# A change to a kernel

A Trainium2 kernel in raw Bass. Each change is traced through the code before it is run; then its result is given, and at the end why.

## The inputs

The reference program's inputs, by name, type and shape:

~~~text
x: float32 [8, 256, 288]
cond_1152: float32 [8, 288]
L0_cond_qkv_w: float32 [288, 864]
L0_cond_qkv_b: float32 [864]
L0_cond_proj_w: float32 [288, 288]
L0_cond_proj_b: float32 [288]
L0_cond_fc1_w: float32 [288, 1152]
L0_cond_fc1_b: float32 [1152]
L0_cond_fc2_w: float32 [1152, 288]
L0_cond_fc2_b: float32 [288]
L0_cond_ada_w: float32 [288, 1728]
L0_cond_ada_b: float32 [1728]
L1_cond_g1: float32 [1]
L1_cond_g2: float32 [1]
L1_cond_qkv_w: float32 [864, 288]
L1_cond_qkv_b: float32 [864]
L1_cond_qg: float32 [1]
L1_cond_kg: float32 [1]
L1_cond_proj_w: float32 [288, 288]
L1_cond_proj_b: float32 [288]
L1_cond_fc1_w: float32 [1152, 288]
L1_cond_fc1_b: float32 [1152]
L1_cond_fc2_w: float32 [288, 1152]
L1_cond_fc2_b: float32 [288]
L1_cond_ada_w: float32 [1728, 288]
L1_cond_ada_b: float32 [1728]
~~~

## The kernel

This version passes the check below. Parts that the changes do not touch are left out, as marked.

~~~python
from contextlib import ExitStack
import numpy as np
import concourse.bass as bass
from concourse import mybir
F32 = mybir.dt.float32
F32R = mybir.dt.float32r
U32 = mybir.dt.uint32
I32 = mybir.dt.int32
ALU = mybir.AluOpType
ACT = mybir.ActivationFunctionType
AX = mybir.AxisListType
P = 128
NB = 8
FREE = 2
TOK = 256
NT = TOK // P
D = 288
H = 16
DH = D // H
F = 4 * D
NM = F // P
REM = D - 2 * P
KREM = 3 * REM + 2
BH = 7
BLK = BH * DH
TAILH = H - 2 * BH
TAIL = BLK - TAILH * DH
KSUM = 96
GH = 4
# ... lines 30 to 35 stand in the diff
ADA_KIND = 2 * P + 3 * REM
# ... lines 37 to 39 left out
LN_SET = "natural_log_exp_and_others"
BANK_MAX, BANK_ST, BANK_AV, BANK_A, BANK_C = (0, 1), (2, 3), 4, (5, 6), 7
BANK_F1, BANK_F2 = (0, 1, 2), (3, 4)
def wait(eng, sem, value):
    if isinstance(value, int) and value <= 0:
        return
    eng.wait_ge(sem, value)
def held(eng, value):
    return value if isinstance(value, int) else eng.to_reg(value)
class Batch:
    def __init__(self, layer, pair, offset):
        self.pair, self.par = pair + offset // 2, offset % 2
        self.first = isinstance(self.pair, int) and self.pair == 0 and self.par == 0
        b = self.pair * 2 + self.par
        self.n = b + layer * NB
        self.qa = b + 2 * layer * NB
# ... lines 56 to 63 stand in the diff
            step(k, i)
    for i in (5, 6, 7, 8):
        step(0, i)
def mlp_steps(eng, step):
# ... lines 68 to 71 left out
            step(k, i)
# ... lines 73 to 79 stand in the diff
    with ExitStack() as ctx:
        sb = lambda name, shape, dt=F32: ctx.enter_context(nc.sbuf_tensor(name, shape, dt))
        sem = lambda name: ctx.enter_context(nc.semaphore(name))
        x_sb = sb("x_sb", [P, NB // 2, 2, NT, D])
        ident = sb("ident", [P, P])
        sumsel = sb("sumsel", [P, P])
        mask_x = sb("mask_x", [P, 1])
# ... lines 87 to 94 stand in the diff
        s_c = sb("s_c", [P, 3, NB])
        wqkv = sb("wqkv", [P, 5, 3 * D], F32R)
        wproj = sb("wproj", [P, 2, NG, D], F32R)
        waits = sb("waits", [P, 1])
# ... lines 99 to 109 left out
        stack = big[:, :, :, :].rearrange("p a b (h t) -> p a b h t", h=H)
# ... lines 111 to 113 left out
        with ExitStack() as at:
# ... lines 115 to 122 left out
            qk_hi = sa("qk_hi", [P, 3, 2, TOK], F32R)
            qk_lo = sa("qk_lo", [P, 3, 2, TOK], F32R)
            v_sb = sa("v_sb", [P, 2, NT, H, 32])
            mx = sa("mx", [P, NT, H])
            negmax = sa("negmax", [8, 2, TOK], F32R)
            mx_tok = sa("mx_tok", [P, NGT])
            negmax_tok = sa("negmax_tok", [P, NGT], F32R)
            o_sb = sa("o_sb", [P, 2, TOK])
# ... lines 131 to 138 stand in the diff
            b2 = sm("b2", [P, D])
            g_y = sm("g_y", [P, 2, 3, TOK])
            g_hi = sm("g_hi", [P, 2, NM, TOK], F32R)
            g_lo = sm("g_lo", [P, 2, NM, TOK], F32R)
        with ExitStack() as ad:
            sd = lambda name, shape, dt=F32: ad.enter_context(nc.sbuf_tensor(name, shape, dt))
            stage_again = sd("stage_again", [P, 2, F])
# ... lines 146 to 151 stand in the diff
        v_rows = sq[:, :].rearrange("p (t d) -> p t d", t=NT)
        v_group = v_sb[:, :, :, :, :].rearrange("p a t h e -> p a (t h) e")
        v_dram = nc.dram_tensor("v_scratch", (2, TOK, D), F32, kind="Internal").ap()
        ps = ctx.enter_context(nc.psum_tensor("ps", [P, 8, 512], F32))
# ... lines 156 to 164 left out
        zeroed = sem("zeroed")
        bn_done, stats_done, var_done, rstd_done = sem("bn_done"), sem("stats_done"), sem("var_done"), sem("rstd_done")
        z_done, zt_ps, y_done = sem("z_done"), sem("zt_ps"), sem("y_done")
        hs_hi, hs_rem, hs_lo = sem("hs_hi"), sem("hs_rem"), sem("hs_lo")
        qk_ps, row_done, v_ps, v_done = sem("qk_ps"), sem("row_done"), sem("v_ps"), sem("v_done")
# ... lines 170 to 172 left out
        qkt_ps, qky_done, qkhi_done, qklo_done = sem("qkt_ps"), sem("qky_done"), sem("qkhi_done"), sem("qklo_done")
        stack_in = [sem("stack_in0"), sem("stack_in1")]
        max_ps, max_done, maxt_ps, negmax_done = sem("max_ps"), sem("max_done"), sem("maxt_ps"), sem("negmax_done")
        maxrow_in = [sem("maxrow_in0"), sem("maxrow_in1")]
        st_ps, exp_done, av_ps, o_done = sem("st_ps"), sem("exp_done"), sem("av_ps"), sem("o_done")
        sum_ps, ln_done, recip_done = sem("sum_ps"), sem("ln_done"), sem("recip_done")
        oy_done, ohi_done, olo_done = sem("oy_done"), sem("ohi_done"), sem("olo_done")
        proj_ps, res_done, x_att = sem("proj_ps"), sem("res_done"), sem("x_att")
# ... lines 181 to 202 left out
        def chunk_end(layer, phase):
# ... lines 204 to 210 stand in the diff
            return B.qa if phase == 0 else B.qm
        block = ctx.enter_context(nc.Block())
        @block.sync
        def _(sp):
# ... lines 215 to 222 left out
            def load_gate(B, phase):
                if phase == 0:
                    if isinstance(B.b, int) and B.b < 2:
                        wait(sp, f2g_done, NT * (NB * B.layer - 1 + B.b) if B.layer else 0)
                    else:
                        wait(sp, res_done, (B.n - 1) * NT)
                elif isinstance(B.b, int) and B.b < 2:
                    sp.wait_ge(res_done, NT * (NB * (B.layer + 1) - 1 + B.b))
                else:
                    wait(sp, f2g_done, (B.n - 1) * NT)
# ... lines 233 to 265 stand in the diff
            def max_row_tok(B):
                sp.wait_ge(negmax_done, B.n * 2 + 2)
                for half in range(2):
                    sp.dma_start(stack[KSUM:KSUM + 1, B.par, 0, 8 * half:8 * half + 8, :].bitcast(F32),
# ... lines 270 to 302 stand in the diff
                    if i >= 0:
                        f = Batch(layer, k, i)
                        load_gate(f, 1)
# ... lines 306 to 349 left out
        def _(pool):
# ... lines 351 to 367 left out
            def h_lo(B, phase):
                q = q_of(B, phase)
                pool.wait_ge(hs_hi, q + 1)
                pool.tensor_tensor(hs[:, B.par, 3:5, :], y[:, 0:2, :], hs[:, B.par, 0:2, :].bitcast(F32),
                                   ALU.subtract).then_inc(hs_lo, 1)
# ... lines 373 to 385 left out
            def qk_low(B, unit):
                rows = BLK
                pool.wait_ge(qkhi_done, B.n * 3 + (unit + 1))
                pool.tensor_tensor(qk_lo[0:rows, unit, :, :], qk_y[0:rows, unit, :, :],
# ... lines 390 to 396 stand in the diff
                xt = x_sb[:, B.pair, B.par, t, :]
# ... lines 398 to 423 stand in the diff
                par = (B.par + j) % 2
# ... lines 425 to 430 left out
            def mlp(layer):
                def step(k, i):
# ... lines 433 to 441 stand in the diff
                        g_low(e, 1)
# ... lines 443 to 464 left out
        def _(act):
# ... lines 466 to 484 left out
            def qk_out(B, t, side):
                act.wait_ge(qk_ps, B.n * 4 + (2 * t + side + 1))
                if t == 0 and side == 0:
                    wait(act, qkt_ps, B.n * 3)
                bank = BANK_A[side]
                act.activation(qk_row[:, t, side * D:(side + 1) * D], ps[:, bank, 0:D], ACT.Copy
                               ).then_inc(row_done, 1)
            def squares(B, t):
                m = B.n - NB
                act.wait_ge(row_done, B.n * 4 + (2 * t + 2))
                wait(act, ss_done, m * NT + t)
                act.activation(sq[:, :], qk_row[:, t, :], ACT.Square).then_inc(sq_done, 1)
            def heads_out(B, unit):
# ... lines 498 to 500 left out
                if unit < 2:
                    act.activation(qk_y[0:rows, unit, :, :].rearrange("p a t -> p (a t)"), ps[0:rows, bank, :],
                                   ACT.Copy, scale=qk_gain[0:rows, B.layer, unit:unit + 1]).then_inc(qky_done, 1)
                else:
                    act.activation(qk_y[0:rows, 2, 0, :], ps[0:rows, bank, 0:TOK], ACT.Copy,
                                   scale=qk_gain[0:rows, B.layer, 0:1])
                    act.activation(qk_y[0:rows, 2, 1, :], ps[0:rows, bank, TOK:2 * TOK], ACT.Copy,
                                   scale=qk_gain[0:rows, B.layer, 1:2]).then_inc(qky_done, 1)
# ... lines 509 to 515 stand in the diff
                for half in range(2):
                    wait(act, maxrow_in[half], B.n * 16)
                act.activation(negmax_tok[:, :], mx_tok[:, :], ACT.Copy, scale=-1.0).then_inc(negmax_done, 2)
            def exps_tok(B, e):
                act.wait_ge(st_ps, B.n * H + 2 * e + 2)
                wait(act, av_ps, B.n * NG + (e // 2 - 1))
                act.activation(prob[:, e % 4 * 2:e % 4 * 2 + 2, 0, :],
                               ps[:, BANK_ST[e % 2], :].rearrange("p (a t) -> p a t", a=2), ACT.Exp
                               ).then_inc(exp_done, 2)
            def exps(B, h):
                act.wait_ge(st_ps, B.n * H + (h + 1))
                g = h // GH
                wait(act, av_ps, B.n * NG + (g - 1))
                act.activation(prob[:, h % (2 * GH), :, :].rearrange("p a t -> p (a t)"),
                               ps[:, BANK_ST[h % 2], :], ACT.Exp).then_inc(exp_done, 1)
            def o_copy(B, g):
                act.wait_ge(av_ps, B.n * NG + (g + 1))
                wait(act, oy_done, B.n * NG + (g - 1))
                act.activation(o_sb[:, g % 2, :], ps[:, BANK_AV, 0:TOK], ACT.Copy).then_inc(o_done, 1)
            def reciprocals(B, g):
                act.wait_ge(sum_ps, B.n * NG + (g + 1))
                wait(act, recip_done, B.n * NG + g)
                act.activation(lnsum[:, :], ps[:, BANK_C, 0:TOK], ACT.Ln).then_inc(ln_done, 1)
                act.wait_ge(ln_done, B.n * NG + (g + 1))
                wait(act, oy_done, B.n * NG + (g - 1))
# ... lines 541 to 585 stand in the diff
                act.wait_ge(f1_ps, B.n * NM + (m + 1))
                if m % 3 == 0:
                    wait(act, glo_done, B.n * 3 + (j - 1))
                func = ACT.Gelu if B.layer == 0 else ACT.Gelu_apprx_tanh
                act.activation(g_y[:, (B.par + j) % 2, m % 3, :], ps[:, BANK_F1[m % 3], 0:TOK], func
                               ).then_inc(gelu_done, 1)
# ... lines 592 to 605 stand in the diff
            act.activation(c_e[:, :, :], c_t[:, :, :], ACT.Exp, scale=-1.0).then_inc(c_chain, 1)
# ... lines 607 to 618 left out
        def _(dve):
# ... lines 620 to 656 left out
                        ins.then_inc(z_done, 1)
# ... lines 658 to 663 stand in the diff
                dve.scalar_tensor_tensor(out=rem, in0=rem.bitcast(F32), scalar=mask_x[:, 0:1], in1=y[:, 2, :],
                                         op0=ALU.mult, op1=ALU.add).then_inc(hs_rem, 1)
            def v_out(B, t):
                dve.wait_ge(v_ps, B.n * NT + (t + 1))
                wait(dve, av_ps, B.n * NG - NG if isinstance(B.n, int) else B.n * NG + (-NG))
# ... lines 669 to 715 left out
            def head_max(B, h):
                dve.wait_ge(max_ps, B.n * H + (h + 1))
                if h == 0:
                    wait(dve, maxt_ps, (B.n - NB) * 2)
                dve.tensor_reduce(mx[:, :, h], ps[:, BANK_MAX[h % 2], :].rearrange("p (a t) -> p a t", a=NT),
                                  AX.X, ALU.max).then_inc(max_done, 1)
            def group_max(B, e):
                dve.wait_ge(max_ps, B.n * H + 2 * e + 2)
                if e == 0:
                    wait(dve, negmax_done, B.n * 2)
                g = token_group(e // 2, e % 2, 0)
                dve.tensor_reduce(mx_tok[:, g:g + GH], ps[:, BANK_MAX[e % 2], :].rearrange("p (a t) -> p a t", a=GH),
                                  AX.X, ALU.max).then_inc(max_done, 2)
            def divide(B, g):
                G = B.n * NG
                dve.wait_ge(recip_done, G + (g + 1))
                wait(dve, olo_done, G + (g - 1))
# ... lines 733 to 740 stand in the diff
                    dve.wait_ge(gate_in[B.par], gate_count(B, 0))
                if B.layer == 1 and isinstance(B.b, int) and B.b == 0:
                    dve.wait_ge(x_mlp, NT * NB)
                dve.wait_ge(x_att, B.n * NT + (t + 1 - NT + FREE))
# ... lines 745 to 782 stand in the diff
                if j == 0:
                    wait(dve, f2_ps, B.n * NT - NT if isinstance(B.n, int) else B.n * NT + (-NT))
                par = (B.par + j) % 2
                dve.tensor_copy(g_hi[:, B.par, 3 * j:3 * j + 3, :], g_y[:, par, :, :]).then_inc(ghi_done, 1)
            def bias_gate(B, t):
# ... lines 788 to 794 left out
                dve.tensor_tensor(res[:, t, :], ps[:, BANK_F2[t], 0:D], b2[:, :], ALU.add).then_inc(f2b_done, 1)
                dve.wait_ge(f2b_done, B.n * NT + (t + 1))
                dve.tensor_tensor(res[:, t, :], res[:, t, :], gate[:, B.par, :], ALU.mult).then_inc(f2g_done, 1)
            def mlp(layer):
                def step(k, i):
                    d, e, f = Batch(layer, k, i + 2), Batch(layer, k, i + 1), Batch(layer, k, i)
# ... lines 801 to 811 stand in the diff
# ... lines 812 to 865 left out
        def _(pe):
# ... lines 867 to 874 stand in the diff
                        ins = pe.transpose(ps[:, BANK_A[0], blk * TOK + t * P:blk * TOK + (t + 1) * P],
                                           z[:, t, blk * P:(blk + 1) * P], ident[:, :])
# ... lines 877 to 887 left out
            def qk(B, t, part):
                n = B.n
# ... lines 890 to 900 stand in the diff
                if unit == 0:
                    if B.layer == 0:
                        pe.wait_ge(row_done, n * 4 + 4)
# ... lines 904 to 946 left out
            def prob_v_tok(B, u):
# ... lines 948 to 951 left out
                for half in range(2):
                    e = 2 * u + half
                    p4 = prob[:, e % 4 * 2:e % 4 * 2 + 2, 0, :]
                    for c in range(GH):
                        ins = pe.matmul(ps[32 * c:32 * c + 32, BANK_AV, half:TOK:2],
# ... lines 957 to 970 stand in the diff
                    pe.wait_ge(maxrow_in[h // 8], B.n * 16 + 16)
                wait(pe, exp_done, B.n * H + (h - 1))
                q, k = stack[0:KSUM + 1, B.par, 0, h, :], stack[0:KSUM + 1, B.par, 1, h, :]
# ... lines 974 to 988 left out
            def spread_sums(B, g):
                pe.wait_ge(o_done, B.n * NG + (g + 1))
                pe.matmul(ps[:, BANK_C, 0:TOK], sumsel[:, :], o_sb[:, g % 2, :], start=True, stop=True).then_inc(sum_ps, 1)
            def project(B, t):
# ... lines 993 to 1066 stand in the diff
                    pe.wait_ge(hs_rem, B.qm + 1)
                    pe.wait_ge(hs_lo, B.qm + 1)
                wait(pe, gelu_done, B.n * NM + (m - 2))
# ... lines 1070 to 1075 left out
            def fc2(B, t):
# ... lines 1077 to 1080 left out
                tok, n = slice(t * P, (t + 1) * P), 0
# ... lines 1082 to 1086 left out
                ins.then_inc(f2_ps, 1)
# ... lines 1088 to 1100 stand in the diff
                        for m in range(5, NM):
# ... lines 1102 to 1135 left out
def kernel(**inputs):
# ... lines 1137 to 1140 left out
    def blocks(w):
        t = np.zeros((P, 3, w.shape[1]), f32)
        t[:, 0], t[:, 1] = w[0:P], w[P:2 * P]
# ... lines 1144 to 1150 stand in the diff
    ada_cols = np.array(ada_cols + list(range(2 * D, 3 * D)) + list(range(5 * D, 6 * D)))
    ins = {"x": np.ascontiguousarray(a["x"])}
    ada_b = np.zeros((NB, 2, ADA), f32)
    for layer in range(2):
# ... lines 1155 to 1160 left out
        wproj = np.zeros((P, NG, D), f32)
# ... lines 1162 to 1164 left out
        wproj[DH, 0] = g("proj_b")
# ... lines 1166 to 1193 left out
~~~

## The check

Each version is built for the chip and then run in the instruction-level simulator with its race detector on. The run must end, and the outputs must be finite and agree with the reference within bounds. A version can fail by a data race, a semaphore race, a deadlock, NaN or inf, wrong values, a read of memory that it has not written, or a refusal by the build. The simulator fills memory that was never written with NaN and refuses most reads of bytes that still belong to an earlier tile. The race detector takes semaphore waits and drains, with what follows from them, as order. Queue order serves between TensorE's matmuls and transposes, except in the row-tile case below; on another engine it does not order a compute instruction's write after an earlier compute instruction's read, whatever the distance. It also counts as data races, when nothing orders them, two engines on one PSUM bank and 32-partition quadrant, reads included; two matmuls from different row tiles of one tiling mode into one bank and quadrant; and two Pool instructions in which different Q7 cores both read or both write the same 16 partitions, the cores being counted from each operand's start partition. A wait on an engine's compute instruction covers its earlier compute instructions. Most reads of SBUF or PSUM bytes last written under another tensor's name are refused, padding included.

## Change 1, to the kernel above

~~~diff
--- before.py
+++ after.py
@@ -30,6 +30,7 @@
 NG = H // GH
 SLOTS = 16
 TG = TOK // 32
+STACK_DMAS = 12
 NGT = TOK // TG
 MROW = 3 * DH
 BIG = 2.0 ** 100
@@ -56,8 +57,26 @@
         self.qm = b + (2 * layer + 1) * NB
         self.layer = layer
         self.b = b
+NORM = (1, 1)
+Z_T = (8, 5)
+SPLIT_H = (12, 9)
+QK = ((0, 2), (0, 2))
+HEADS_T = (4, 10)
+V = (10, 7)
+PROJECT = ((0, 2), (9, 13))
+PROB_V, GROUP_PACE = (3, 5), (2, 4)
+O_COPY, SUMS, RECIP, DIVIDE = 1, 2, 3, 4
+def groups_at(layer, st, s, after):
+    got = []
+    for g in range(NG):
+        at = PROB_V[layer] + GROUP_PACE[layer] * g + after
+        if at == s and st.has_c:
+            got.append((st.c, g))
+        if at == s + SLOTS and st.has_t:
+            got.append((st.t, g))
+    return got
 def attention_steps(eng, step):
-    for i in (-2, -1, 0):
+    for i in (-3, -2, -1, 0):
         step(0, i)
     with eng.Fori(0, 2) as k:
         for i in (1, 2):
@@ -73,7 +92,12 @@
     for i in (6, 7):
         step(0, i)
 def max_heads(s):
-    return [h for h in range(H) if 3 + h * 13 // H == s]
+    return [h for h in range(H) if 4 + h * 12 // H == s]
+class Stages:
+    def __init__(self, layer, k, i):
+        self.n, self.a, self.b, self.c, self.t = (Batch(layer, k, i + o) for o in (3, 2, 1, 0, -1))
+        self.has_n, self.has_a, self.has_b = i + 3 <= 7, 0 <= i + 2 <= 7, 0 <= i + 1 <= 7
+        self.has_c, self.has_t = 0 <= i <= 7, i >= 1
 def token_group(u, half, c):
     return 16 * half + GH * u + c
 def build(nc, A, out):
@@ -87,8 +111,6 @@
         mask_w = sb("mask_w", [P, 1])
         gains = sb("gains", [P, 4])
         qk_gain = sb("qk_gain", [P, 2, 2])
-        apart = sb("apart", [TG, 2, TOK])
-        apart_r = sb("apart_r", [TG, 2, TOK], F32R)
         neg_half = sb("neg_half", [P, NT])
         floor = sb("floor", [P, 2, NT])
         mod = sb("mod", [P, 2, 4, 3, NB // 2, 2])
@@ -131,8 +153,8 @@
             lnsum = sa("lnsum", [P, TOK])
             recip = sa("recip", [P, 2, TOK])
             o_y = sa("o_y", [P, 2, TOK])
-            o_hi = sa("o_hi", [P, NG, TOK], F32R)
-            o_lo = sa("o_lo", [P, NG, TOK], F32R)
+            o_hi = sa("o_hi", [P, 2, NG, TOK], F32R)
+            o_lo = sa("o_lo", [P, 2, NG, TOK], F32R)
         with ExitStack() as ml:
             sm = lambda name, shape, dt=F32: ml.enter_context(nc.sbuf_tensor(name, shape, dt))
             stage = sm("stage", [P, 2, F])
@@ -146,6 +168,8 @@
             ada_w = sd("ada_w", [P, 3, ADA])
             ada_row = sd("ada_row", [NB, ADA])
             ada_b = sd("ada_b", [NB, 2, ADA])
+            apart = sd("apart", [TG, 2, TOK])
+            apart_r = sd("apart_r", [TG, 2, TOK], F32R)
             c_e = sd("c_e", [P, 3, NB])
             c_t = sd("c_t", [P, 3, NB])
         by_group = lambda rows, par, side, g: big[0:rows, par, side, g::NGT]
@@ -204,7 +228,7 @@
             return chunk_base(layer, phase) + (4 if phase == 0 else 6)
         def stack_count(B, back):
             use = B.pair + 4 * B.layer + (1 if B.par or not back else 0)
-            return use * (18 * 16)
+            return use * (STACK_DMAS * 16)
         def gate_count(B, phase):
             return (B.pair + (4 * (2 * B.layer + phase) + 1)) * 16
         def q_of(B, phase):
@@ -233,33 +257,41 @@
                 sp.dma_start(gate[:, B.par, :],
                              gates_view[B.layer, B.pair, B.par, phase, :].partition_broadcast(P)
                              ).then_inc(gate_in[B.par], 16)
-            def stack_block(B, blk, free):
-                heads = slice(BH * blk, BH * blk + (BH if blk < 2 else TAILH))
-                if blk < 2:
-                    parts = [(0, 0, blk, 0), (1, 1, blk, 0)]
-                else:
-                    parts = [(0, 2, 0, TAIL), (1, 2, 1, TAIL)]
-                for side, unit, half, first in parts:
-                    made = held(sp, B.n * 3 + (unit + 1))
-                    if side == 0:
-                        wait(sp, st_ps, free)
-                    sp.wait_ge(qkhi_done, made)
-                    hi = qk_hi[first:BLK, unit, half, :].bitcast(F32)
-                    lo = qk_lo[first:BLK, unit, half, :].bitcast(F32)
-                    order = (hi, hi, lo) if side == 0 else (hi, lo, hi)
-                    for r, part in enumerate(order):
-                        if part is lo:
-                            sp.wait_ge(qklo_done, made)
-                        sp.dma_start(stack[DH * r:DH * r + DH, B.par, side, heads, :].bitcast(F32), part
-                                     ).then_inc(stack_in[B.par], 16)
+            def stack_rows(B, side, free):
+                made = held(sp, B.n * 3 + (side + 1))
+                if side == 0:
+                    wait(sp, st_ps, free)
+                sp.wait_ge(qkhi_done, made)
+                hi = qk_hi[0:BLK, side, :, :].rearrange("p a t -> p (a t)").bitcast(F32)
+                lo = qk_lo[0:BLK, side, :, :].rearrange("p a t -> p (a t)").bitcast(F32)
+                for r, part in zip((0, 1, 2) if side == 0 else (0, 2, 1), (hi, hi, lo)):
+                    if part is lo:
+                        sp.wait_ge(qklo_done, made)
+                    to = stack[DH * r:DH * r + DH, B.par, side, 0:2 * BH, :].rearrange("d (h a) t -> d h (a t)", a=2)
+                    sp.dma_start(to.bitcast(F32), part).then_inc(stack_in[B.par], 16)
+            def stack_tail(B, free):
+                made = held(sp, B.n * 3 + 3)
+                wait(sp, st_ps, free)
+                sp.wait_ge(qkhi_done, made)
+                hi = qk_hi[TAIL:BLK, 2, :, :].bitcast(F32)
+                lo = qk_lo[TAIL:BLK, 2, :, :].bitcast(F32)
+                to = lambda r, side: stack[DH * r:DH * r + DH, B.par, side, 2 * BH:H, :].bitcast(F32)
+                sp.dma_start(to(0, 0), hi[:, 0, :]).then_inc(stack_in[B.par], 16)
+                sp.dma_start(to(0, 1), hi[:, 1, :]).then_inc(stack_in[B.par], 16)
+                sp.dma_start(to(1, 0), hi[:, 0, :]).then_inc(stack_in[B.par], 16)
+                sp.dma_start(to(2, 1), hi[:, 1, :]).then_inc(stack_in[B.par], 16)
+                sp.wait_ge(qklo_done, made)
+                sp.dma_start(to(2, 0), lo[:, 0, :]).then_inc(stack_in[B.par], 16)
+                sp.dma_start(to(1, 1), lo[:, 1, :]).then_inc(stack_in[B.par], 16)
             def max_row(B, half):
                 sp.wait_ge(negmax_done, B.n * 2 + (half + 1))
                 sp.dma_start(stack[KSUM:KSUM + 1, B.par, 0, 8 * half:8 * half + 8, :].bitcast(F32),
                              negmax[:, half, :].bitcast(F32)).then_inc(maxrow_in[half], 16)
-            def v_scatter(B):
+            def v_to_dram(B):
                 sp.wait_ge(v_done, (B.n + 1) * NT)
                 sp.dma_start(v_dram[B.par].rearrange("(t p) d -> p t d", t=NT), v_rows[:, :, :]
                              ).then_inc(vrow_out, 16)
+            def v_to_groups(B):
                 sp.wait_ge(vrow_out, (B.n + 1) * 16)
                 sp.dma_start(v_group[:, B.par, :, 0:DH],
                              v_dram[B.par].rearrange("(j g) (h d) -> h j g d", j=TG, h=H)).then_inc(v_in[B.par], 16)
@@ -270,33 +302,24 @@
                                  negmax_tok[64 * half:64 * half + 64, :].bitcast(F32)).then_inc(maxrow_in[half], 16)
             def attention(layer):
                 def step(k, i):
-                    a, b, c = Batch(layer, k, i + 2), Batch(layer, k, i + 1), Batch(layer, k, i)
-                    has_a, has_b, has_c = i + 2 <= 7, 0 <= i + 1 <= 7, 0 <= i <= 7
-                    if has_c:
-                        load_gate(c, 0)
-                    if layer == 0:
-                        if has_b:
-                            v_scatter(b)
-                        if has_a:
-                            if i == -2:
-                                sp.wait_ge(zeroed, 6)
-                            for blk in range(3):
-                                stack_block(a, blk, c.n * H + H if has_c else 0)
-                        if has_b:
-                            max_row_tok(b)
-                        return
-                    if has_a:
+                    st = Stages(layer, k, i)
+                    if layer == 1 and st.has_c:
+                        max_row(st.c, 1)
+                    if st.has_c:
+                        load_gate(st.c, 0)
+                    if layer == 1 and st.has_b:
+                        max_row(st.b, 0)
+                    if st.has_a:
                         if i == -2:
                             sp.wait_ge(zeroed, 6 if layer == 0 else 10)
-                        stack_block(a, 0, c.n * H + BH if has_c else 0)
-                    if has_b:
-                        max_row(b, 0)
-                    if has_a:
-                        stack_block(a, 1, c.n * H + 2 * BH if has_c else 0)
-                    if has_b:
-                        max_row(b, 1)
-                    if has_a:
-                        stack_block(a, 2, c.n * H + H if has_c else 0)
+                        full = H if layer == 0 else 2 * BH
+                        stack_rows(st.a, 0, st.c.n * H + full if st.has_c else 0)
+                        stack_rows(st.a, 1, 0)
+                        stack_tail(st.a, st.c.n * H + H if st.has_c else 0)
+                    if layer == 0 and st.has_b:
+                        v_to_dram(st.b)
+                        max_row_tok(st.b)
+                        v_to_groups(st.b)
                 attention_steps(sp, step)
             def mlp(layer):
                 def step(k, i):
@@ -390,7 +413,7 @@
                                    qk_hi[0:rows, unit, :, :].bitcast(F32), ALU.subtract).then_inc(qklo_done, 1)
             def o_low(B, g):
                 pool.wait_ge(ohi_done, B.n * NG + (g + 1))
-                pool.tensor_tensor(o_lo[:, g, :], o_y[:, g % 2, :], o_hi[:, g, :].bitcast(F32),
+                pool.tensor_tensor(o_lo[:, B.par, g, :], o_y[:, g % 2, :], o_hi[:, B.par, g, :].bitcast(F32),
                                    ALU.subtract).then_inc(olo_done, 1)
             def add_attention(B, t):
                 pool.wait_ge(res_done, B.n * NT + (t + 1))
@@ -398,26 +421,20 @@
                 pool.tensor_tensor(xt, xt, res[:, t, :], ALU.add).then_inc(x_att, 1)
             def attention(layer):
                 def step(k, i):
-                    a, c, t_ = Batch(layer, k, i + 2), Batch(layer, k, i), Batch(layer, k, i - 1)
-                    has_a, has_c, has_t = i + 2 <= 7, 0 <= i <= 7, i >= 1
+                    st = Stages(layer, k, i)
                     for s in range(SLOTS):
-                        if has_a and s == 0:
-                            norm_scale(a, 0)
-                        if has_t and s == 2:
-                            o_low(t_, 3)
-                        if has_a and s == 4:
-                            h_lo(a, 0)
-                        if has_t and s in (5, 6):
-                            add_attention(t_, s - 5)
-                        if has_c and s in (7, 11, 15):
-                            o_low(c, (s - 7) // 4)
-                        if has_a and layer == 0 and s in (10, 11, 12):
-                            qk_low(a, s - 10)
-                        if has_a and layer == 1:
-                            if s in (9, 10):
-                                qk_norm(a, s - 9)
-                            if s in (12, 13, 14):
-                                qk_low(a, s - 12)
+                        for g in groups_at(layer, st, s, DIVIDE):
+                            o_low(*g)
+                        if st.has_n and s == NORM[layer] + 1:
+                            norm_scale(st.n, 0)
+                        if st.has_n and s == SPLIT_H[layer]:
+                            h_lo(st.n, 0)
+                        if st.has_t and s - 2 in PROJECT[layer]:
+                            add_attention(st.t, PROJECT[layer].index(s - 2))
+                        if st.has_a and layer == 1 and s in (7, 8):
+                            qk_norm(st.a, s - 7)
+                        if st.has_a and HEADS_T[layer] + 2 <= s < HEADS_T[layer] + 5:
+                            qk_low(st.a, s - HEADS_T[layer] - 2)
                 attention_steps(pool, step)
             def g_low(B, j):
                 pool.wait_ge(ghi_done, B.n * 3 + (j + 1))
@@ -433,9 +450,10 @@
                     d, e, f = Batch(layer, k, i + 2), Batch(layer, k, i + 1), Batch(layer, k, i)
                     if i + 2 <= 7:
                         norm_scale(d, 1)
-                        h_lo(d, 1)
                     if 0 <= i + 1 <= 7:
                         g_low(e, 0)
+                    if i + 2 <= 7:
+                        h_lo(d, 1)
                     if 0 <= i:
                         add_mlp(f, 0)
                     if 0 <= i + 1 <= 7:
@@ -509,7 +527,7 @@
             def negate_max(B, half):
                 act.wait_ge(maxt_ps, (B.n - NB) * 2 + (half + 1))
                 wait(act, maxrow_in[half], B.n * 16)
-                act.activation(negmax[:, half, :], ps[0:8, BANK_C, 0:TOK], ACT.Copy, scale=-1.0
+                act.activation(negmax[:, half, :], ps[0:8, BANK_AV, TOK:2 * TOK], ACT.Copy, scale=-1.0
                                ).then_inc(negmax_done, 1)
             def negate_max_tok(B):
                 act.wait_ge(max_done, B.n * H + H)
@@ -541,45 +559,34 @@
                 act.activation(recip[:, g % 2, :], lnsum[:, :], ACT.Exp, scale=-1.0).then_inc(recip_done, 1)
             def attention(layer):
                 def step(k, i):
-                    a, b, c, t_ = (Batch(layer, k, i + o) for o in (2, 1, 0, -1))
-                    has_a, has_b, has_c, has_t = i + 2 <= 7, 0 <= i + 1 <= 7, 0 <= i <= 7, i >= 1
-                    act.preload_act_table_set(LN_SET)
+                    st = Stages(layer, k, i)
+                    if not (i > 1 and isinstance(k, int)) and i != 2:
+                        act.preload_act_table_set(LN_SET)
                     for s in range(SLOTS):
-                        if has_c and layer == 0 and s % 2 == 0:
-                            exps_tok(c, s // 2)
-                        if has_c and layer == 1:
-                            exps(c, s)
-                        if has_t and s == 0:
-                            o_copy(t_, 3)
-                        if has_t and s == 1:
-                            reciprocals(t_, 3)
-                        if has_a:
-                            if s == 3:
-                                modulate(a, 0)
-                            if s == 5:
-                                qk_out(a, 0, 0)
-                                qk_out(a, 0, 1)
-                            if s == 6:
-                                qk_out(a, 1, 0)
-                                if layer == 1:
-                                    squares(a, 0)
-                            if s == 7:
-                                qk_out(a, 1, 1)
-                                if layer == 1:
-                                    squares(a, 1)
-                            first = 9 if layer == 0 else 11
-                            if s in (first, first + 1, first + 2):
-                                heads_out(a, s - first)
-                        if has_c and s in (5, 9, 13):
-                            o_copy(c, (s - 5) // 4)
-                        if has_c and s in (6, 10, 14):
-                            reciprocals(c, (s - 6) // 4)
-                        if has_b and layer == 0 and s == 15:
-                            negate_max_tok(b)
-                        if has_b and layer == 1 and s == 11:
-                            negate_max(b, 0)
-                        if has_b and layer == 1 and s == 15:
-                            negate_max(b, 1)
+                        if st.has_c and layer == 0 and s < 8:
+                            exps_tok(st.c, s)
+                        if st.has_c and layer == 1:
+                            exps(st.c, s)
+                        for g in groups_at(layer, st, s, O_COPY):
+                            o_copy(*g)
+                        for g in groups_at(layer, st, s, RECIP):
+                            reciprocals(*g)
+                        if st.has_n and s == Z_T[layer] + 1:
+                            modulate(st.n, 0)
+                        if st.has_a and s - 1 in QK[layer]:
+                            t = QK[layer].index(s - 1)
+                            qk_out(st.a, t, 0)
+                            qk_out(st.a, t, 1)
+                        if st.has_a and layer == 1 and s - 2 in QK[layer]:
+                            squares(st.a, QK[layer].index(s - 2))
+                        if st.has_a and HEADS_T[layer] + 1 <= s < HEADS_T[layer] + 4:
+                            heads_out(st.a, s - HEADS_T[layer] - 1)
+                        if st.has_b and layer == 0 and s == 12:
+                            negate_max_tok(st.b)
+                        if layer == 1 and st.has_c and s == 2:
+                            negate_max(st.c, 1)
+                        if layer == 1 and st.has_b and s == 12:
+                            negate_max(st.b, 0)
                 attention_steps(act, step)
             def gelus(B, m):
                 j = m // 3
@@ -592,14 +599,17 @@
             def mlp(layer):
                 def step(k, i):
                     d, e = Batch(layer, k, i + 2), Batch(layer, k, i + 1)
-                    if i + 2 <= 7:
-                        modulate(d, 1)
                     if i == -2:
                         split_hi(layer, 1)
                     if i == -1:
                         act.wait_ge(x_att, NT * NB * (layer + 1) + FREE)
                     if 0 <= i + 1 <= 7:
-                        for m in range(NM):
+                        for m in range(5):
+                            gelus(e, m)
+                    if i + 2 <= 7:
+                        modulate(d, 1)
+                    if 0 <= i + 1 <= 7:
+                        for m in range(5, NM):
                             gelus(e, m)
                 mlp_steps(act, step)
             act.wait_ge(ada_in, 16)
@@ -658,6 +668,8 @@
             def h_hi(B, phase):
                 q = q_of(B, phase)
                 dve.wait_ge(y_done, (q + 1) * 3)
+                if phase == 0:
+                    wait(dve, v_ps, B.n * NT - NT if isinstance(B.n, int) else B.n * NT + (-NT))
                 dve.tensor_copy(hs[:, B.par, 0:3, :], y[:, :, :]).then_inc(hs_hi, 1)
                 dve.wait_ge(hs_hi, q + 1)
                 rem = hs[:, B.par, 2, :]
@@ -733,8 +745,8 @@
                 dve.tensor_tensor(o_y[:, g % 2, :], o_sb[:, g % 2, :], recip[:, g % 2, :], ALU.mult).then_inc(oy_done, 1)
                 dve.wait_ge(oy_done, G + (g + 1))
                 if g == 0:
-                    wait(dve, proj_ps, B.n * NT)
-                dve.tensor_copy(o_hi[:, g, :], o_y[:, g % 2, :]).then_inc(ohi_done, 1)
+                    wait(dve, proj_ps, B.n * NT - NT if isinstance(B.n, int) else B.n * NT + (-NT))
+                dve.tensor_copy(o_hi[:, B.par, g, :], o_y[:, g % 2, :]).then_inc(ohi_done, 1)
             def gated(B, t):
                 dve.wait_ge(proj_ps, B.n * NT + (t + 1))
                 if t == 0:
@@ -745,38 +757,34 @@
                 dve.tensor_tensor(res[:, t, :], ps[:, BANK_C, 0:D], gate[:, B.par, :], ALU.mult).then_inc(res_done, 1)
             def attention(layer):
                 def step(k, i):
-                    a, b, c, t_ = (Batch(layer, k, i + o) for o in (2, 1, 0, -1))
-                    has_a, has_b, has_c, has_t = i + 2 <= 7, 0 <= i + 1 <= 7, 0 <= i <= 7, i >= 1
+                    st = Stages(layer, k, i)
                     for s in range(SLOTS):
-                        if has_a and s == 0:
-                            if layer == 0 and i == 0:
+                        if st.has_n and s == NORM[layer]:
+                            if layer == 0 and i == -1:
                                 dve.wait_ge(x_rest, 16 * (NB // 2 - 1))
-                            stats(a, 0)
-                        if has_a and s == 1:
-                            normalize(a, 0)
-                        if has_t and s == 2:
-                            divide(t_, 3)
-                        if has_a and s == 3:
-                            h_hi(a, 0)
-                        if has_t and s in (5, 6):
-                            gated(t_, s - 5)
-                        if has_b and s in (1, 2):
-                            v_out(b, s - 1)
-                        if has_c and s in (7, 11, 15):
-                            divide(c, (s - 7) // 4)
-                        if has_a and layer == 1 and s in (7, 8):
-                            head_sums(a, s - 7)
-                        if has_a and layer == 1 and s == 8:
-                            rsqrt_heads(a)
-                        first = 10 if layer == 0 else 12
-                        if has_a and s in (first, first + 1, first + 2):
-                            qk_high(a, s - first)
-                        if has_b:
+                            stats(st.n, 0)
+                        if st.has_n and s == NORM[layer] + 2:
+                            normalize(st.n, 0)
+                        for g in groups_at(layer, st, s, DIVIDE):
+                            divide(*g)
+                        if st.has_n and s == SPLIT_H[layer]:
+                            h_hi(st.n, 0)
+                        if st.has_t and s - 1 in PROJECT[layer]:
+                            gated(st.t, PROJECT[layer].index(s - 1))
+                        if st.has_b and s == V[layer] + 1:
+                            v_out(st.b, 0)
+                            v_out(st.b, 1)
+                        if st.has_a and layer == 1 and s - 3 in QK[layer]:
+                            head_sums(st.a, QK[layer].index(s - 3))
+                        if st.has_a and layer == 1 and s == 6:
+                            rsqrt_heads(st.a)
+                        if st.has_a and HEADS_T[layer] + 2 <= s < HEADS_T[layer] + 5:
+                            qk_high(st.a, s - HEADS_T[layer] - 2)
+                        if st.has_b and layer == 0 and 4 <= s < 12:
+                            group_max(st.b, s - 4)
+                        if st.has_b and layer == 1:
                             for h in max_heads(s):
-                                if layer == 1:
-                                    head_max(b, h)
-                                elif h % 2:
-                                    group_max(b, h // 2)
+                                head_max(st.b, h)
                 attention_steps(dve, step)
             def g_high(B, j):
                 dve.wait_ge(gelu_done, B.n * NM + 3 * (j + 1))
@@ -801,11 +809,13 @@
                     if i + 2 <= 7:
                         stats(d, 1)
                         normalize(d, 1)
-                        h_hi(d, 1)
                     if i == -2:
                         split_lo(layer, 1)
                     if 0 <= i + 1 <= 7:
                         g_high(e, 0)
+                    if i + 2 <= 7:
+                        h_hi(d, 1)
+                    if 0 <= i + 1 <= 7:
                         g_high(e, 1)
                     if 0 <= i:
                         bias_gate(f, 0)
@@ -867,8 +877,6 @@
             def transpose_z(B, phase):
                 q = q_of(B, phase)
                 pe.wait_ge(z_done, q * 4 + 4)
-                if phase == 0 and not B.first:
-                    pe.wait_ge(v_done, B.n * NT)
                 wait(pe, y_done, q * 3)
                 for blk in range(2):
                     for t in range(NT):
@@ -890,11 +898,11 @@
                 if t == 0 and part == 0:
                     pe.wait_ge(hs_rem, B.qa + 1)
                     pe.wait_ge(hs_lo, B.qa + 1)
+                    wait(pe, qky_done, n * 3)
                 if t == 1:
                     pe.wait_ge(row_done, n * 4 + (part + 1))
                 rows_product(BANK_A[part], B, t, wqkv, slice(part * D, (part + 1) * D)).then_inc(qk_ps, 1)
             def v_product(B, t):
-                pe.wait_ge(qky_done, B.n * 3 + 3)
                 rows_product(BANK_A[t], B, t, wqkv, slice(2 * D, 3 * D)).then_inc(v_ps, 1)
             def heads_transpose(B, unit):
                 n = B.n
@@ -957,14 +965,11 @@
                                         v_group[:, B.par, token_group(u, half, c), :],
                                         p4[:, c // 2, c % 2 * P:(c % 2 + 1) * P], start=True, stop=True)
                 ins.then_inc(av_ps, 1)
-            def transpose_max(B, half, has_c, c):
+            def transpose_max(B, half):
                 pe.wait_ge(max_done, B.n * H + 8 * (half + 1))
-                if has_c:
-                    pe.wait_ge(ln_done, c.n * NG + (2 + half))
-                elif half == 1:
-                    pe.wait_ge(negmax_done, B.n * 2 + 1)
+                wait(pe, negmax_done, B.n * 2 + half)
                 for t in range(NT):
-                    ins = pe.transpose(ps[0:8, BANK_C, t * P:(t + 1) * P], mx[:, t, 8 * half:8 * half + 8], ident[:, :])
+                    ins = pe.transpose(ps[0:8, BANK_AV, TOK + t * P:TOK + (t + 1) * P], mx[:, t, 8 * half:8 * half + 8], ident[:, :])
                 ins.then_inc(maxt_ps, 1)
             def scores(B, h):
                 if h % 8 == 0:
@@ -993,74 +998,97 @@
                 if t == 0:
                     pe.wait_ge(ohi_done, (B.n + 1) * NG)
                     pe.wait_ge(olo_done, (B.n + 1) * NG)
-                    pe.wait_ge(ln_done, (B.n + 1) * NG)
-                else:
-                    pe.wait_ge(res_done, B.n * NT + 1)
                 tok, n = slice(t * P, (t + 1) * P), 0
                 for g in range(NG):
                     for o, w in ((o_hi, 0), (o_hi, 1), (o_lo, 0)):
-                        ins = pe.matmul(ps[:, BANK_C, 0:D], o[:, g, tok], wproj[:, w, g, :],
+                        ins = pe.matmul(ps[:, BANK_C, 0:D], o[:, B.par, g, tok], wproj[:, w, g, :],
                                         start=(n == 0), stop=(n == 3 * NG - 1))
                         n += 1
                 ins.then_inc(proj_ps, 1)
             def attention(layer):
                 def step(k, i):
-                    a, b, c, t_ = (Batch(layer, k, i + o) for o in (2, 1, 0, -1))
-                    has_a, has_b, has_c, has_t = i + 2 <= 7, 0 <= i + 1 <= 7, 0 <= i <= 7, i >= 1
+                    st = Stages(layer, k, i)
+                    a, b, c, t_ = st.a, st.b, st.c, st.t
+                    def free_a(stage):
+                        if stage == "z":
+                            if st.has_a and layer == 0:
+                                pe.wait_ge(qky_done, a.n * 3 + 3)
+                            elif st.has_a:
+                                pe.wait_ge(row_done, a.n * 4 + 4)
+                        elif stage == "v":
+                            if st.has_n:
+                                pe.wait_ge(y_done, (st.n.qa + 1) * 3)
+                            elif st.has_a and layer == 1:
+                                pe.wait_ge(row_done, a.n * 4 + 4)
+                            elif st.has_a:
+                                pe.wait_ge(qky_done, a.n * 3 + 3)
+                            else:
+                                pe.wait_ge(qky_done, b.n * 3 + 3)
+                        elif layer == 1:
+                            if st.has_b:
+                                pe.wait_ge(v_done, b.n * NT + NT)
+                            elif st.has_n:
+                                pe.wait_ge(y_done, (st.n.qa + 1) * 3)
+                    def free_c(stage, part):
+                        if layer == 0:
+                            if stage == "project":
+                                pe.wait_ge(*((ln_done, (t_.n + 1) * NG) if part == 0 else (res_done, t_.n * NT + 1)))
+                            elif part == 0:
+                                if st.has_t:
+                                    pe.wait_ge(res_done, (t_.n + 1) * NT)
+                            else:
+                                pe.wait_ge(ln_done, c.n * NG + part)
+                        elif stage == "project":
+                            if st.has_c:
+                                pe.wait_ge(ln_done, c.n * NG + part + 1)
+                            else:
+                                pe.wait_ge(*((ln_done, (t_.n + 1) * NG) if part == 0 else (res_done, t_.n * NT + 1)))
+                        elif part == 0:
+                            wait(pe, ln_done, c.n * NG)
+                        elif part == 3:
+                            pe.wait_ge(ln_done, t_.n * NG + 3)
+                        elif st.has_t:
+                            pe.wait_ge(res_done, t_.n * NT + part)
+                        else:
+                            pe.wait_ge(ln_done, c.n * NG + part)
                     for s in range(SLOTS):
-                        tok = layer == 0
-                        if has_c and not tok:
+                        if st.has_c and layer == 1:
                             scores(c, s)
-                        if has_c and tok and s % 2 == 0:
-                            scores_tok(c, s // 2)
-                        if has_t and s == 0:
-                            (prob_v_tok if tok else prob_v)(t_, 3)
-                        if has_t and s == 1:
-                            if has_c and not tok:
-                                pe.wait_ge(negmax_done, c.n * 2 + 2)
-                            else:
-                                pe.wait_ge(ln_done, t_.n * NG + 3)
-                            spread_sums(t_, 3)
-                        if has_a and s == 2:
-                            transpose_z(a, 0)
-                        if has_t and s in (4, 5):
-                            project(t_, s - 4)
-                        if has_c and s in (5, 9, 13):
-                            (prob_v_tok if tok else prob_v)(c, (s - 5) // 4)
-                        if has_a and s in (5, 6):
-                            qk(a, s - 5, 0)
-                            qk(a, s - 5, 1)
-                        if has_b and s == 1:
+                        if st.has_c and layer == 0 and s < 8:
+                            scores_tok(c, s)
+                        for g in groups_at(layer, st, s, 0):
+                            (prob_v_tok if layer == 0 else prob_v)(*g)
+                        for B, g in groups_at(layer, st, s, SUMS):
+                            free_c("sums", g)
+                            spread_sums(B, g)
+                        if st.has_a and s in QK[layer]:
+                            t = QK[layer].index(s)
+                            qk(a, t, 0)
+                            qk(a, t, 1)
+                        if st.has_n and s == Z_T[layer]:
+                            free_a("z")
+                            transpose_z(st.n, 0)
+                        if st.has_b and s == V[layer]:
+                            free_a("v")
                             v_product(b, 0)
                             v_product(b, 1)
-                        if has_c and s == 6:
-                            if has_t:
-                                pe.wait_ge(res_done, (t_.n + 1) * NT)
-                            elif not tok:
-                                pe.wait_ge(negmax_done, c.n * 2 + 2)
-                            spread_sums(c, 0)
-                        if has_c and s == 10:
-                            pe.wait_ge(ln_done, c.n * NG + 1)
-                            spread_sums(c, 1)
-                        if has_c and s == 14:
-                            if has_b and not tok:
-                                pe.wait_ge(negmax_done, b.n * 2 + 1)
-                            else:
-                                pe.wait_ge(ln_done, c.n * NG + 2)
-                            spread_sums(c, 2)
-                        first = 9 if layer == 0 else 11
-                        if has_a and s in (first, first + 1, first + 2):
-                            heads_transpose(a, s - first)
-                        if has_b:
+                        if st.has_a and HEADS_T[layer] <= s < HEADS_T[layer] + 3:
+                            if s == HEADS_T[layer]:
+                                free_a("heads")
+                            heads_transpose(a, s - HEADS_T[layer])
+                        if st.has_t and s in PROJECT[layer]:
+                            t = PROJECT[layer].index(s)
+                            free_c("project", t)
+                            project(t_, t)
+                        if st.has_b and layer == 0 and 4 <= s < 12:
+                            max_scores_tok(b, s - 4)
+                        if st.has_b and layer == 1:
                             for h in max_heads(s):
-                                if not tok:
-                                    max_scores(b, h)
-                                elif h % 2:
-                                    max_scores_tok(b, h // 2)
-                        if has_b and not tok and s == 11:
-                            transpose_max(b, 0, has_c, c)
-                        if has_b and not tok and s == 15:
-                            transpose_max(b, 1, has_c, c)
+                                max_scores(b, h)
+                        if layer == 1 and st.has_c and s == 1:
+                            transpose_max(c, 1)
+                        if layer == 1 and st.has_b and s == 11:
+                            transpose_max(b, 0)
                 attention_steps(pe, step)
             def fc1(B, m):
                 if m == 0:
@@ -1088,13 +1116,13 @@
             def mlp(layer):
                 def step(k, i):
                     d, e, f = Batch(layer, k, i + 2), Batch(layer, k, i + 1), Batch(layer, k, i)
-                    if i + 2 <= 7:
-                        transpose_z(d, 1)
                     if i == -1:
                         pe.wait_ge(w_lo, chunk_end(layer, 1))
                     if 0 <= i + 1 <= 7:
                         for m in range(5):
                             fc1(e, m)
+                    if i + 2 <= 7:
+                        transpose_z(d, 1)
                     if 0 <= i:
                         fc2(f, 0)
                     if 0 <= i + 1 <= 7:
@@ -1144,7 +1172,7 @@
         for r in range(3):
             t[REM * r:REM * (r + 1), 2] = w[2 * P:]
         return t
-    order = [h * DH + d for blk in (range(0, BH), range(BH, 2 * BH), range(2 * BH, H)) for d in range(DH) for h in blk]
+    order = [h * DH + d for blk in (range(0, 2 * BH, 2), range(1, 2 * BH, 2), range(2 * BH, H)) for d in range(DH) for h in blk]
     cols = np.array(order + [D + o for o in order] + list(range(2 * D, 3 * D)))
     kinds = (0, 1, 3, 4)
     ada_cols = [j for kind in kinds for j in list(range(kind * D, (kind + 1) * D)) + list(range(kind * D + 2 * P, (kind + 1) * D)) * 2]
~~~

### Trace

1. Hunks in order.
- Constants: `STACK_DMAS = 12`, stage tables, `groups_at`, prologue from i=-3, `max_heads` 4..15, `Stages`.
- Buffers: `apart` and `apart_r` move to the `ad` scope; `o_hi`/`o_lo` gain a parity axis.
- SP: `stack_rows`/`stack_tail` (`stack_in`, `st_ps`), split v scatter, new attention order.
- Pool: `o_low` parity, stage slots, `h_lo` after `g_low(e, 0)`.
- ACT: `negate_max` reads `BANK_AV` columns 256:512 instead of `BANK_C`; new slots; `modulate` moves among the gelus.
- DVE: `h_hi` waits `v_ps`; `divide` waits one batch further back; new slots.
- PE: waits leave `transpose_z`, `v_product` and `project`; `transpose_max` writes `BANK_AV`; `free_a`/`free_c` guard banks 5, 6 and 7; MLP transpose moves.
- Host: head order becomes even heads, odd heads, tail.

2. Trip counts. The prologue runs i=-3..0, the loop i=1,2 for k=0,1, the epilogue 5..8. `has_n` covers batch 0 at i=-3 and batch 7 at i=4 (k=1, i=2). `has_t` covers batch 0 at i=1 and batch 7 at i=8. Each stage sees eight batches.

3. Is the stack layout still right? In `stack_rows` partition d*7+h, half a goes to stack row d, head 2h+a, by `"d (h a) t -> d h (a t)"`. The host order gives half 0 heads 0,2..12 and half 1 heads 1,3..13. These agree. The DMA count is 2 sides × 3 + 6 = 12, matching `STACK_DMAS`. Side 1 passes `free` 0, but SP has already waited for side 0 on `st_ps` at c.n*16+14 (layer 1) or +16 (layer 0), and heads 14 and 15 wait for 16.

4. `o_hi` parity: `divide` g=0 waits `proj_ps` at n*2-2, so batch n-2, the same parity, has been projected. That closes the reuse.

5. Banks 5 and 6, layer 1: qk at s=0,2; z at 5 after `row_done` a.n*4+4; v at 7 after `y_done` of n; heads at 10 after `v_done`; next qk after `qky_done` n*3. Layer 0: qk 0,2; heads 4..6; z at 8 after `qky_done`; v at 10 after `y_done`; next qk waits `hs_rem`, which DVE signals from `h_hi` at s=12, behind `v_out` at s=11. Every handover has a wait.

6. Bank 7, layer 1: sums at s=7, 11, 15 and 3; project at 9 and 13. Sums(c,0) at 7 waits `ln_done` c.n*4, project 0 at 9 waits c.n*4+1, sums 1 at 11 waits `res_done` t.n*2+1, project 1 at 13 waits `ln_done` c.n*4+2, sums 2 at 15 waits `res_done` t.n*2+2, sums 3 at 3 waits t.n*4+3. The chain holds.

7. Deadlock in layer 1? SP's `max_row(c, 1)` needs ACT at s=2, which needs `transpose_max(c, 1)` at PE s=1, which needs `head_max(c, 15)` at the previous s=15. Scores head 8 reads it at s=8. `max_row(b, 0)` needs ACT s=12, feeding scores in the following step. No cycle appears in these lines.

8. Bank 4 now carries two products. Its users in layer 1's attention: `prob_v` at s=5, 9, 13 and, for t, group 3 at 5+12=17, that is s=1; `o_copy` at 6, 10, 14 and 2; `transpose_max(b, 0)` at 11, `transpose_max(c, 1)` at 1; `negate_max` at 12 and 2. Columns are disjoint (0:256 against 256:512), but the Trainium skill's PSUM page states that two engines on one bank and quadrant collide even on disjoint columns. Partitions 0:8 lie in quadrant 0, which `o_copy` reads whole.

9. At s=11, is `transpose_max(b, 0)` behind `o_copy(c, 1)` from s=10? On PE, `spread_sums(c, 1)` runs at 9+2=11, earlier in the same s, and waits `o_done` at c.n*4+2. This one closes.

10. At s=1 of an i with t and c (layer 1, k=0, i=1: t=batch 0, n=8; c=batch 1, n=9). PE order: `scores(c, 1)`, `prob_v(t, 3)`, `transpose_max(c, 1)`. The matching `spread_sums(t, 3)`, with its wait for `o_done` at 8*4+4=36, stands at s=3, after the transpose.

The transpose waits only:
- `max_done` 9*16+16=160: DVE's `head_max(c, 15)`, previous step's s=15, with nothing about `o_copy(t, 3)` before it.
- `negmax_done` 9*2+1=19: ACT's `negate_max`, at previous s=12, earlier in ACT's queue than `o_copy(t, 3)` at s=2.

`o_copy(t, 3)` waits `av_ps` 36, raised by that same `prob_v(t, 3)`, and `oy_done`. So no PE wait keeps that write of bank 4 quadrant 0 from ACT's read. Could an earlier PE wait cover it? It cannot: `o_copy(t, 3)` itself depends on `prob_v(t, 3)`, and only `transpose_max` follows that on PE. The body of `prob_v` is left out, but no wait preceding its matmuls can include a reader of its result.

11. Reverse direction. `negate_max(c, 1)` at s=2 against `prob_v(c, 0)` at 5: exponentials of head 3, needed for group 0, come after it on ACT, so that closes if `prob_v` waits for its group as its inputs require. `negate_max(b, 0)` at s=12 against `prob_v(c, 2)` at 13: group 2 needs heads 8..11, whose `exps(c, 11)` precedes the negate; `scores(c, 13)` waits for c.n*16+12, again head 11. No printed line orders PE after the negate, a second pair of the same kind, though `prob_v`'s own waits are left out.

12. MLP: gelus 0..4 need fc1 m=0..4; `modulate(d)` needs the z transpose, which PE issues after those; `h_hi` follows `g_high(e, 0)`, which needs gelus 0..2. No cycle.

13. `apart` under the `ad` scope: its writer and readers are left out, so nothing is claimed there. Weighing: no PE wait orders step 10's pair, from the first layer-1 step with both t and c; step 11 adds a likely one. The detector should report PE against ACT on PSUM bank 4, quadrant 0, as a data race.

Verdict before the run: it fails with a data race (chance of passing: 6 in 100).

### Result

The version failed with a data race.

~~~text
PsumBankConflict: PSUM bank conflict (core 0): Activation READ(ps) and the earlier PE WRITE(ps) both use PSUM bank 4, partitions 0-31, and nothing orders them: the earlier instruction is PE instruction #2789 and engine Activation is only synchronized with PE instructions through #2776.
Prior Instruction I-9845 :  PE Matmult out=[dt.float32@ps_set+2048:[[4096, 32], [1, 256]]] in=[dt.float32@prob_set+256:[[4096, 128], [1, 256]], dt.float32@v_sb_set+768:[[2048, 128], [1, 32]]] start_tensor_calc=False stop_tensor_calc=True tile_size=(128, 32) tile_position=(0, 0) 
Current Instruction I-3089 : ACT Activation wait:S[maxrow_in0]>=144 out=[dt.float32r@negmax_set:[[512, 8], [1, 256]]] in=[dt.float32@ps_set+2304:[[4096, 8], [1, 256]], 0, -1, 0] func=ActivationFunctionType.Copy  update:S[negmax_done]++1
~~~

## Trying a fix

Step 11's second pair: `maxrow_in0` 144 makes I-3089 `negate_max(b, 0)`, n=9; I-9845, head 8 (`v_sb` 768), is `prob_v(c, 2)`. PE needs `negmax_done` before groups 2 and 0. For step 10's pair the patch puts `transpose_max(c, 1)` behind `spread_sums(t, 3)`; waiting at s=1 would deadlock against `exps(c, 2)`.

~~~diff
--- before.py
+++ after.py
@@ -584,5 +584,5 @@
                         if st.has_b and layer == 0 and s == 12:
                             negate_max_tok(st.b)
-                        if layer == 1 and st.has_c and s == 2:
+                        if layer == 1 and st.has_c and s == 4:
                             negate_max(st.c, 1)
                         if layer == 1 and st.has_b and s == 12:
@@ -1057,6 +1057,10 @@
                         if st.has_c and layer == 0 and s < 8:
                             scores_tok(c, s)
-                        for g in groups_at(layer, st, s, 0):
-                            (prob_v_tok if layer == 0 else prob_v)(*g)
+                        for B, g in groups_at(layer, st, s, 0):
+                            if layer == 1 and g == 0:
+                                pe.wait_ge(negmax_done, B.n * 2 + 2)
+                            if layer == 1 and g == 2 and st.has_b:
+                                pe.wait_ge(negmax_done, b.n * 2 + 1)
+                            (prob_v_tok if layer == 0 else prob_v)(B, g)
                         for B, g in groups_at(layer, st, s, SUMS):
                             free_c("sums", g)
@@ -1086,5 +1090,5 @@
                             for h in max_heads(s):
                                 max_scores(b, h)
-                        if layer == 1 and st.has_c and s == 1:
+                        if layer == 1 and st.has_c and s == 3:
                             transpose_max(c, 1)
                         if layer == 1 and st.has_b and s == 11:
~~~

Groups 0 and 2 now follow the negates that read bank 4, and the moved transpose follows the `o_done` wait of `spread_sums(t, 3)`. `head_max(b, 0)` at s=4 still finds `maxt_ps`; `max_row(c, 1)` still precedes `scores(c, 8)`; the awaited negates at s=4 and 12 need only earlier PE slots. The main risk is a second fault in layer-1 steps with both t and c, which the run had not reached. Chance of passing: 77 in 100.

The patched version passed the check.

The patch cures the reported pair and keeps the parity buffers, stack DMAs and slot tables. It gives up the early slots of the second max half, s=1 and 2, for 3 and 4. "PE needs `negmax_done` before groups 2 and 0" holds for group 0 only after that move: before it, `scores(c, 5)` waited for `exps(c, 3)`. No run tested the step 10 hunks alone, and the patched version was not run on a chip.

## Why change 1 failed

The deciding rule, stated by the check, is that two engines must not be on one bank and quadrant when nothing orders them; the Trainium skill's PSUM page says that on the chip two engines there at the same time collide, whatever the columns. Before the change the max sat in `BANK_C`, and a `negmax_done` wait stood before `spread_sums(c, 2)`; the change dropped it and put none before `prob_v(c, 2)`, the next write to the max's new bank. The page reports `PSUM_COLLISION` and damaged data on trn2, so a run on the chip could read wrong maxima when the two overlap (not run).

The trace in hindsight. Step 8 decided it, and step 11 named the pair reported. The trace led with another pair.

Step 13 ranked the two pairs by how sure they were, not by when they occur: step 10's pair begins at i=1, step 11's at i=0.

Step 11 rested on left-out `prob_v` lines; the message settles that doubt for `prob_v(c, 2)`. Its `prob_v(c, 0)` half closes on a printed line: `scores(c, 5)` waits `exp_done` n·16+4, met by `exps(c, 3)`, which follows the negate at s=2.

Step 10's pair was not reported, and the code orders it: on ACT `o_copy(t, 3)` follows `exps(c, 2)`, which waits for `scores(c, 2)`, and PE issues that after `transpose_max(c, 1)`. In the patched version `transpose_max(c, 1)` at s=3 follows `spread_sums(t, 3)`, which waits for `o_copy(t, 3)`.

To carry over. When a product moves into unused columns of a PSUM bank that another product uses, list every writer and reader of that bank and quadrant in time order, and look for a wait, direct or through other instructions, at each change of engine, including from a reader to the next TensorE write. Waits that guarded the old bank need a counterpart at the new one, unless other waits already order the accesses there.
